# A change to a kernel

A Trainium2 kernel in raw Bass. Each change is traced through the code before it is run; then its result is given, and at the end why.

## The inputs

From the reference program:

~~~python
kernel_name = 'mk_early_fusion_embed_d1_tok_img256_r4_73974f'
~~~

The reference program's inputs, by name, type and shape:

~~~text
x: float32 [64, 64, 64, 3]
x_txt: int32 [64, 77]
L0_tok_fc0_w: float32 [3, 32]
L0_tok_fc0_b: float32 [32]
L0_tok_ln0_g: float32 [32]
L0_tok_ln0_b: float32 [32]
L0_tok_w1r: float32 [4, 32, 32, 12, 12]
L0_tok_w1i: float32 [4, 32, 32, 12, 12]
L0_tok_w2r: float32 [4, 32, 32, 12, 12]
L0_tok_w2i: float32 [4, 32, 32, 12, 12]
L0_tok_conv_w: float32 [4, 32, 32]
L0_tok_conv_b: float32 [4, 32]
L0_tok_ln_g: float32 [4, 32]
L0_tok_ln_b: float32 [4, 32]
L0_tok_fc1_w: float32 [32, 128]
L0_tok_fc1_b: float32 [128]
L0_tok_fc2_w: float32 [128, 64]
L0_tok_fc2_b: float32 [64]
L0_tok_fc3_w: float32 [64, 1]
L0_tok_fc3_b: float32 [1]
L0_txt_token_emb: float32 [8000, 64]
L0_txt_instr_emb: float32 [1024, 64]
L0_txt_arg_emb: float32 [1024, 64]
L0_txt_gamma: float32 [64]
L0_txt_beta: float32 [64]
L0_attn_W_qkv: float32 [192, 64]
L0_attn_W_proj: float32 [64, 64]
L0_attn_b_proj: float32 [64]
L0_attn_temperature: float32 [1]
L0_ffn_route_id: int32 [64]
L0_ffn_Wi: float32 [128, 64]
L0_ffn_bi: float32 [128]
L0_ffn_Wr: float32 [2, 16, 128, 128]
L0_ffn_br: float32 [2, 16, 128]
L0_ffn_Ws: float32 [2, 1, 128, 128]
L0_ffn_bs: float32 [2, 1, 128]
L0_ffn_Wo: float32 [64, 128]
L0_ffn_bo: float32 [64]
~~~

## The kernel

This version passes the check below. Parts that the changes do not touch are left out, as marked.

~~~python
import numpy as np
import concourse.bass as bass
from concourse import mybir
from contextlib import ExitStack
F32 = mybir.dt.float32
I32 = mybir.dt.int32
ALU = mybir.AluOpType
ACT = mybir.ActivationFunctionType
AX = mybir.AxisListType
IMGS, Y, X, C = 64, 64, 64, 32
PAIRS = IMGS // 2
KX, KYH = 12, 12
KY = 2 * KYH
MODES = KYH * KX
LAYERS = 4
CH = C // 2
STEM = 0
COUPLES = PAIRS // 2
TRIG = 2 * KX
# ... lines 20 to 25 left out
ROWBUFS = 4
# ... lines 27 to 30 left out
def waits_apart(eng, passed):
    eng.sem_inc(passed, 1)
# ... lines 33 to 49 left out
def token_network(nc, t, tokens):
    with ExitStack() as ctx:
        def sb(name, shape, dt=F32):
            return ctx.enter_context(nc.sbuf_tensor(name, shape, dt))
# ... lines 54 to 67 stand in the diff
        zt = [sb(f"zt{h}", [128, 2, 512]) for h in range(2)]
        var = [sb(f"var{u}", [128, 16]) for u in range(2)]
        rstd = [sb(f"rstd{u}", [128, 16]) for u in range(2)]
# ... lines 71 to 77 stand in the diff
        hst = [wsb[:, 16 * p:16 * p + 16].rearrange("p m s c -> p (m s c)") for p in range(2)]
        ident = sb("ident", [128, 128])
        d1 = sb("d1", [128, 2, 2 * KX, 2])
        cy = sb("cy", [128, KY])
        gbx = sb("gbx", [128, LAYERS, 2, C])
# ... lines 83 to 88 stand in the diff
        cb = sb("cb", [64, LAYERS, C])
        cbm = sb("cbm", [64, LAYERS])
        f0 = sb("f0", [128, C, 16])
# ... lines 92 to 94 left out
        fc1 = sb("fc1", [128, 128])
        fc1b = sb("fc1b", [128, 1])
# ... lines 97 to 115 left out
        ps = ctx.enter_context(nc.psum_tensor("ps", [128, 8, 512], F32))
# ... lines 117 to 129 left out
        passed = sem("passed")
        zeroed = sem("zeroed")
# ... lines 132 to 155 left out
        z_psr = sem("z_psr")
        zb_ready = [sem(f"zb_ready{c}") for c in range(2)]
        zl_psr = sem("zl_psr")
# ... lines 159 to 161 left out
        gt_in = [sem(f"gt_in{p}") for p in range(2)]
# ... lines 163 to 165 left out
        g_out = [sem(f"g_out{n}") for n in range(ROWBUFS)]
        gt_ready = sem("gt_ready")
# ... lines 168 to 178 left out
        tnorm = sem("tnorm")
        trstd_ready = sem("trstd_ready")
        txt_out = sem("txt_out")
# ... lines 182 to 188 stand in the diff
        NCONST = 16 * len(loads)
        NLATE = 16 * len(late_loads)
        def rank(s, g):
            return s * PAIRS + g
# ... lines 193 to 195 left out
        def stored(eng, s, r):
            if r >= ROWBUFS:
                eng.wait_ge(g_out[r % ROWBUFS], 32 * (KY // ROWBUFS * (s - 1) + r // ROWBUFS))
        def z_part(tile, c, n):
            return tile[0:64 + 2 * TRIG].rearrange("k e (c n) -> k c e n", n=16)[:, c:c + n]
        def z_part_last(tile, c, n):
            return tile[0:64 + 2 * TRIG].rearrange("k e (v c r) -> k c (e v) r", v=2, r=8)[:, c:c + n]
# ... lines 203 to 205 left out
        def _(sp):
            for dst, src in loads:
                sp.dma_start(dst[:], src[:]).then_inc(const_in, 16)
            sp.wait_ge(xin_ones, 2)
            def load_x(i, p):
                for u in range(2):
                    sp.dma_start(xin[p][64 * u:64 * u + 48], t["x"][bass.ds(2 * i + p, 1), u]
                                 .rearrange("a k j n -> (a k) j n")).then_inc(xin_in[p], 16)
            for p in range(2):
                load_x(0, p)
            for dst, src in late_loads:
# ... lines 217 to 223 stand in the diff
                    waits_apart(sp, passed)
                sp.dma_start(wsb[:, bass.ds(i * WCH, WCH)], t["w"][bass.ds(s, 1), :, bass.ds(i * WCH, WCH)]
                             .rearrange("a p m s c -> (a p) m s c")).then_inc(w_in, 16)
            def h_half(g, h):
                return h_dram[bass.ds(g, 1), :, 1024 * h:1024 * h + 1024].rearrange("a p n -> (a p) n")
            def store_h(s, g, h):
                sp.wait_ge(hc_ready, 4 * rank(s, g) + 2 * h + 2)
                waits_apart(sp, passed)
                sp.dma_start(h_half(g, h), ho[h][:].rearrange("p a n -> p (a n)")).then_inc(h_out[h], 16)
            def load_h(b, g, h):
                sp.dma_start(hc[b][:, 8 * h:8 * h + 8, :].rearrange("p a n -> p (a n)"), h_half(g, h)
# ... lines 235 to 243 stand in the diff
                    if p == 0 and h == 0:
                        load_w(0, i)
                    if h == 1 and (nxt := behind(i, p, 0, -4, 2)):
                        sp.wait_ge(main_ready, 2 * rank(0, g) + 2)
                        waits_apart(sp, passed)
# ... lines 249 to 252 left out
            def between(s, final):
                for h in range(2):
                    sp.wait_ge(h_out[h], 16 * PAIRS * s)
                waits_apart(sp, passed)
                for b in range(2 if final else 1):
                    for h in range(2):
                        load_h(b, b, h)
                for r in range(KY):
                    row = (s - 1) * KY + r
# ... lines 262 to 280 stand in the diff
                    g = 2 * i + p
                    if p == 0 and h == 0 and behind(i, p, h, 0, 2):
                        load_w(s, i)
                    if nxt := where(i, p, h, -2):
                        sp.wait_ge(main_ready, 2 * rank(s, g) + h + 1)
# ... lines 286 to 292 stand in the diff
                        for lag in (3, 2):
                            if c := where(i, p, h, lag):
                                store_h(s, *c)
                each_step(sp, step, 2, 2)
            def last_pass(s):
                between(s, True)
                def step(i, p, h):
# ... lines 300 to 306 stand in the diff
                        waits_apart(sp, passed)
                        load_h(p, *nxt)
                    if h == 0 and (c := behind(i, p, 1, 4, 2)):
                        n = 2 * c[0] + c[1]
                        sp.wait_ge(hst_ready, 2 * n + 2)
                        waits_apart(sp, passed)
                        for m in range(2):
                            for k in range(2):
                                for u in range(2):
                                    row = 32 * (2 * k + u)
                                    sp.dma_start(
                                        tokens[bass.ds(2 * n + m, 1)].rearrange("a y x -> (a y) x")[0:Y]
# ... lines 319 to 326 left out
            with sp.Fori(1, LAYERS) as s:
                layer_pass(s)
            last_pass(LAYERS)
# ... lines 330 to 333 left out
        def _(pe):
# ... lines 335 to 346 left out
            def widen(s, b, g, h):
                q = 2 * rank(s, g) + h
                pe.wait_ge(norm_ready, 2 * q if is_last(s) else 2 * q - 2)
                if h == 0:
                    if is_last(s):
                        pe.wait_ge(zl_ready, 8 * g + 8)
                    else:
                        for c in range(2):
                            pe.wait_ge(zb_ready[c], rank(s, g) - PAIRS + 1)
                for u in range(2):
                    k = slice(64 * u, 64 * u + 2 * TRIG)
                    nc.tensor.matmul(main_ps(s, h, u), ex[k], zb[b][k, h, :],
                                     start=True, stop=False, skip_group_check=True, tile_position=(64 * u, 0))
            def conv(s, b, g, h):
                if is_last(s):
                    pe.wait_ge(h_in[b][h], 16 * ((LAYERS - 1) * PAIRS * (1 - b) + (g - b) // 2 + 1) if isinstance(g, int)
                               else loaded_last(b, g))
                else:
                    pe.wait_ge(h_in[b][h], 16 * (rank(s, g) - PAIRS + 1))
                if isinstance(g, int) and g == 0 and h == 0:
                    pe.wait_ge(cw_ready, s)
                waits_apart(pe, passed)
                for r in range(8):
                    for u in range(2):
                        for m in range(2):
                            k = slice(64 * u, 64 * u + 64)
# ... lines 373 to 377 left out
            def modes(z, b, k, col):
                for c in range(2):
# ... lines 380 to 386 stand in the diff
                if first == 0:
                    pe.wait_ge(gt_ready, rank(s, g) - PAIRS + 1)
                    pe.wait_ge(x_ready, PAIRS * s if isinstance(g, int) and g < 3 else rank(s, g) - 2)
                    waits_apart(pe, passed)
                for k in range(first, end):
                    last = modes(z_mid, 0, k, k)
                if end == 16:
                    last.then_inc(z_psr, 1)
            def i1_last(b, g, h, e):
                if h == 0 and e == 0:
                    pe.wait_ge(gt_ready, rank(LAYERS, g) - PAIRS + 1)
                if isinstance(g, int):
                    at_least(pe, zl_ready, 8 * g + 4 * h + 2 * e)
                waits_apart(pe, passed)
                for k in range(4):
                    last = modes(z_last, b, 8 * h + 4 * e + k, k)
                last.then_inc(zl_psr, 1)
            def turn(s, b, g, h, k):
                n = 4 * rank(s, g) + 2 * h
# ... lines 406 to 410 left out
                for a in range(4):
                    src = hp[b][:, :, :, :, 8 * h + 4 * k + a].rearrange("p u c v -> p (u c v)")
                    last = nc.tensor.transpose(t_mid[:, 128 * a:128 * a + 128], src, ident[:])
                last.then_inc(t_ready, 1)
            def turn_last(g, h, k):
# ... lines 416 to 418 left out
                for a in range(4):
                    src = zt[h][:].rearrange("p u (n r) -> p (u n) r", r=8)[:, :, 2 * a + k]
                    last = nc.tensor.transpose(t_last[:, 128 * a:128 * a + 128], src, ident[:])
                last.then_inc(t_ready, 1)
            def f1(s, b, g, j):
                if j == 0 and s is STEM:
                    pe.wait_ge(norm_ready, 4 * g + 4)
                elif j == 0:
                    pe.wait_ge(hp_ready, 4 * rank(s, g) + 4)
# ... lines 428 to 437 left out
            def f2(s, b, g, m):
                if m == 0:
                    pe.wait_ge(a_ready, 4 * rank(s, g) + 4)
# ... lines 441 to 499 left out
            def mix(s):
                pe.wait_ge(x_ready, PAIRS * s)
                pe.wait_ge(w_cent, COUPLES * s)
                waits_apart(pe, passed)
                for r in range(KY):
                    row = (s - 1) * KY + r
                    if r >= ROWBUFS:
                        pe.wait_ge(gs_ready, row - ROWBUFS + 1)
                        waits_apart(pe, passed)
# ... lines 509 to 516 left out
                pe.wait_ge(gs_ready, KY * s)
            def fc1_rows(g, h, k):
                n = 4 * g + 2 * h + k
                pe.wait_ge(hc_ready, 4 * PAIRS * LAYERS + n + 1)
                at_least(pe, a2_ready, n)
                pe.wait_ge(zl_ready, batches_before(g, h, k))
                for y in range(4):
                    rows = slice(32 * y, 32 * y + 32)
# ... lines 525 to 583 left out
        def _(act):
            act.wait_ge(const_in, NCONST)
            act.wait_ge(consts_ready, CONSTS)
            def square(s, g, h, u):
# ... lines 588 to 590 left out
                if is_last(s):
                    dst = sql[u][:, :, 0:C, :].rearrange("p v c r -> p v (c r)")
                else:
                    dst = sq[u][:, 0:C, :].rearrange("p (v c) n -> p v (c n)", v=2)
                nc.scalar.activation(dst, main_ps(s, h, u).rearrange("p (v n) -> p v n", v=2), ACT.Square
                                     ).then_inc(sq_ready, 1)
            def gelu(s, g, h, u):
                if u == 0 and h == 0:
                    act.wait_ge(a_psr, 4 * rank(s, g))
                if u == 0 and h == 1:
                    act.wait_ge(t_ready, 4 * rank(s, g))
                act.wait_ge(zt_ready, 4 * (rank(s, g) - PAIRS) + 2 * h + u + 1)
                nc.scalar.activation(hp_unit(0, h, u), zt[h][:, u].rearrange("p (n r) -> p n r", r=8), ACT.Gelu
                                     ).then_inc(hp_ready, 1)
            def hc_copy(s, g, h, k):
                if k == 0:
                    at_least(act, h_out[h], 16 * rank(s, g))
                act.wait_ge(t_ready, 4 * rank(s, g) + 2 * h + k + 1)
                dst = ho[h][:, 4 * k:4 * k + 4].rearrange("p a n -> p (a n)")
                if s is STEM:
                    nc.scalar.activation(dst, t_mid, ACT.Identity, bias=stem_gb[:, 1:2], scale=stem_gb[:, 0:1]).then_inc(hc_ready, 1)
                else:
                    nc.scalar.copy(dst, t_mid).then_inc(hc_ready, 1)
# ... lines 614 to 616 left out
            def affine(g, h, k):
                act.wait_ge(t_ready, 4 * rank(LAYERS, g) + 2 * h + k + 1)
                nc.scalar.activation(ho[h][:, 4 * k:4 * k + 4].rearrange("p a n -> p (a n)"), t_last, ACT.Identity,
                                     bias=lnp[:, 1:2], scale=lnp[:, 0:1]).then_inc(hc_ready, 1)
            def a_copy(s, b, g, j):
                act.wait_ge(a_psr, 4 * rank(s, g) + j + 1)
                nc.scalar.copy(asb[b][:, :, 8 * j:8 * j + 8, :].rearrange("p x g s -> p g x s"),
                               a_ps.rearrange("p (g x s) -> p g x s", g=8, s=2)).then_inc(a_ready, 1)
            def z_copy(s, g):
                act.wait_ge(z_psr, rank(s, g) - PAIRS + 1)
                nc.scalar.copy(z_part(zb[0], CH, CH), z_mid[1][0:64 + 2 * TRIG].rearrange("k (c e n) -> k c e n", c=CH, e=2)
                               ).then_inc(zb_ready[1], 1)
            def x_copy(s, g):
                act.wait_ge(x_psr, rank(s, g) + 1)
                dst, src = xsb[:, :, bass.ds(2 * g, 2)], x_ps.rearrange("p (m k) -> p k m", m=2)
                if s is STEM:
# ... lines 633 to 646 stand in the diff
                    if behind(i, p, h, 0, 2):
                        square(STEM, g, h, 0)
                        square(STEM, g, h, 1)
# ... lines 650 to 662 left out
            def layer(s):
                def even(i, p):
# ... lines 665 to 671 left out
                    if here:
                        square(s, here[0], 0, 1)
                    if old:
# ... lines 675 to 688 stand in the diff
                        square(s, here[0], 1, 0)
                        square(s, here[0], 1, 1)
                    if old:
# ... lines 692 to 701 left out
            def conv_weights(s):
                act.wait_ge(main_ready, 2 * PAIRS * s)
                nc.scalar.copy(cwl[:], cw[:, bass.ds(s - 1, 1)].rearrange("p a n -> p (a n)")).then_inc(cw_ready, 1)
            def gelu1(g, h, k):
                act.wait_ge(f1_psr, 4 * g + 2 * h + k + 1)
                for u in range(2):
                    nc.scalar.activation(a1[:, 2 * u:2 * u + 2, :], f1_ps[:, 2 * u:2 * u + 2, :], ACT.Gelu, bias=fc1b[:]
# ... lines 709 to 727 left out
            stem()
            act.sem_inc(hp_ready, 4 * PAIRS)
            act.wait_ge(late_in, NLATE)
# ... lines 731 to 737 stand in the diff
            for h in range(2):
                act.wait_ge(h_out[h], 16 * PAIRS * LAYERS)
            last_pass(LAYERS)
        @block.vector
        def _(dve):
            def text_rows():
# ... lines 744 to 754 left out
                link(v.tensor_tensor(top[0][:, PAD:], add[0][:, PAD:], pos, ALU.mult))
# ... lines 756 to 761 left out
                for half in range(2):
                    k, r, w = TH * half, slice(64 * half, 64 * half + 64), TH if half == 0 else TXT - TH
                    for m, src in enumerate((state[r, k:k + w], add[b][r, PAD + k:PAD + k + w], args[r, k:k + w])):
                        v.tensor_copy(idx[r, m, 0:w], src).then_inc(idx_ready, 1)
# ... lines 766 to 782 left out
            def text_end(n):
                v, wide = nc.vector, [128, TH, 64]
                if n == 0:
                    dve.wait_ge(trstd_ready, 1)
                    v.tensor_tensor(emb[:], emb[:], tstat[:].unsqueeze(2).to_broadcast(wide), ALU.mult).then_inc(tnorm, 1)
                if n == 1:
                    dve.wait_ge(tnorm, TNORM - 2)
                    v.tensor_tensor(emb[:], emb[:], txt_gb[:, 0:1, :].to_broadcast(wide), ALU.mult).then_inc(tnorm, 1)
# ... lines 791 to 800 left out
            for n, (tile, mean, shape) in enumerate(small):
                nc.vector.tensor_reduce(mean, tile, axis=AX.X, op=ALU.add).then_inc(small_step, 1)
                dve.wait_ge(small_step, 2 * n + 1)
                nc.vector.tensor_scalar(mean, mean, 1.0 / C, None, ALU.mult).then_inc(small_step, 1)
# ... lines 805 to 811 left out
            nc.vector.tensor_scalar(stem_gb[:, 3:4], stem_gb[:, 3:4], float(Y * X), None, ALU.mult).then_inc(consts_ready, 1)
            for gain in (gbx[:, :, 0, :], lnp[:, 0:1], stem_gb[:, 0:1], stem_gb[:, 2:3]):
                nc.vector.tensor_scalar(gain, gain, float(np.sqrt(C)), None, ALU.mult).then_inc(consts_ready, 1)
            nc.vector.memset(ps[:, 5:7, :], 0.0).then_inc(consts_ready, 1)
            dve.wait_ge(consts_ready, CONSTS - 1)
            nc.vector.tensor_scalar(cb[:], cb[:], float(Y * X), None, ALU.mult).then_inc(consts_ready, 1)
            dve.wait_ge(consts_ready, CONSTS)
            def reduce(s, g, h, u):
                n = 4 * rank(s, g) + 2 * h + u
                dve.wait_ge(sq_ready, n + 1)
                if s is STEM:
                    at_least(dve, root_ready, 2 * g + h - 1)
                    dst, src = sums[h][:, u], sq[u][:].rearrange("p c n -> p n c")
                    nc.vector.tensor_reduce(dst, src, axis=AX.X, op=ALU.add).then_inc(var_ready, 1)
                    return
                at_least(dve, rstd_ready, n - 1)
                if is_last(s):
                    dst, src = var[u][:].rearrange("p (v r) -> p v r", v=2), sql[u][:].rearrange("p v c r -> p v r c")
                else:
                    dst, src = var[u][:], sq[u][:].rearrange("p c n -> p n c")
                nc.vector.tensor_reduce(dst, src, axis=AX.X, op=ALU.add).then_inc(var_ready, 1)
            def normalise(s, g, h, u):
                n = 4 * rank(s, g) + 2 * h + u
                dve.wait_ge(rstd_ready, n + 1)
                if is_last(s):
                    dve.wait_ge(t_ready, 2 * (2 * rank(s, g) + h) - 2)
                    by_px = lambda tile: tile.rearrange("p (v c r) -> p v c r", v=2, c=C)
                    scale = rstd[u][:].rearrange("p (v r) -> p v r", v=2).unsqueeze(2).to_broadcast([128, 2, C, 8])
                else:
                    at_least(dve, hp_ready, n - 3)
                    by_px = lambda tile: tile.rearrange("p (c n) -> p c n", c=C)
                    scale = rstd[u][:].unsqueeze(1).to_broadcast([128, C, 16])
                nc.vector.tensor_tensor(by_px(zt[h][:, u]), by_px(main_ps(s, h, u)), scale, ALU.mult).then_inc(norm_ready, 1)
            def stem_scale(g, h):
# ... lines 846 to 850 left out
                v.tensor_tensor(step[h][:], inv[h][:], inv[h][:], ALU.mult).then_inc(newton, 1)
                dve.wait_ge(newton, 4 * q + 2)
                v.scalar_tensor_tensor(step[h][:], step[h][:], -0.5, sums[h][:], ALU.mult, ALU.mult).then_inc(newton, 1)
                dve.wait_ge(newton, 4 * q + 3)
                v.scalar_tensor_tensor(inv[h][:], step[h][:], 1.5, inv[h][:], ALU.add, ALU.mult).then_inc(newton, 1)
            def stem_normalise(b, g, h, u):
# ... lines 857 to 860 left out
                nc.vector.tensor_tensor(hp[b][:, u, :, :, 8 * h:8 * h + 8],
                                        main_ps(STEM, h, u).rearrange("p (c v r) -> p c v r", v=2, r=8),
                                        inv[h][:, u].rearrange("p (v r) -> p v r", v=2).unsqueeze(1).to_broadcast([128, C, 2, 8]),
                                        ALU.mult).then_inc(norm_ready, 1)
            def channels(s, which):
                return gbx[:, bass.ds(s, 1), which, :].rearrange("p a c -> p (a c)")
            def gain(s, g, h, u):
                z = zt[h][:, u].rearrange("p (c n) -> p c n", c=C)
                dve.wait_ge(norm_ready, 4 * rank(s, g) + 2 * h + u + 1)
                nc.vector.tensor_tensor(z, z, channels(s, 0).unsqueeze(2).to_broadcast([128, C, 16]), ALU.mult
                                        ).then_inc(gain_ready, 1)
            def bias(s, g, h, u):
                z = zt[h][:, u].rearrange("p (c n) -> p c n", c=C)
                dve.wait_ge(gain_ready, 4 * rank(s, g) + 2 * h + u + 1)
                nc.vector.tensor_tensor(z, z, channels(s, 1).unsqueeze(2).to_broadcast([128, C, 16]), ALU.add
                                        ).then_inc(zt_ready, 1)
            def z_copy(s, g):
                dve.wait_ge(z_psr, rank(s, g) - PAIRS + 1)
                nc.vector.tensor_copy(z_part(zb[0], 0, CH), z_mid[0][0:64 + 2 * TRIG].rearrange("k (c e n) -> k c e n", c=CH, e=2)
                                      ).then_inc(zb_ready[0], 1)
            def z_copy_last(b, g, h, e):
                dve.wait_ge(zl_psr, 4 * g + 2 * h + e + 1)
                for c in range(2):
# ... lines 884 to 896 stand in the diff
                    dve.wait_ge(w_cent, COUPLES * s + i)
                nc.vector.tensor_reduce(wmean[:], wsb[:, bass.ds(i * WCH, WCH)],
# ... lines 899 to 955 left out
            def last_pass(s):
                def step(i, p, h):
# ... lines 958 to 962 left out
                    if c:
                        normalise(s, *c, 1)
# ... lines 965 to 971 stand in the diff
                        z_copy_last(1 - p, *nxt, 1)
                    if behind(i, p, h, 0, 2):
# ... lines 974 to 983 left out
                nc.vector.tensor_scalar(hst[b][:, 512 * h:512 * h + 512], f3_ps, fc3b[:], None, ALU.add).then_inc(hst_ready, 1)
            def mix(s):
# ... lines 986 to 993 stand in the diff
                        dc = gs[0][0:IMGS, :, 0, 0, :]
                        copy = nc.vector.tensor_tensor(dc, dc, cb[:, bass.ds(s - 1, 1), :]
                                                       .rearrange("p a (g c) -> p (a g) c", g=2), ALU.add)
                    copy.then_inc(gs_ready, 1)
            stem()
            dve.wait_ge(x_ready, PAIRS)
            nc.vector.tensor_scalar(xsb[:, 0, :], xsb[:, 0, :], stem_gb[:, 3:4], None, ALU.add).then_inc(dc_ready, 1)
            dve.sem_inc(gain_ready, 4 * PAIRS)
            text_norm()
            dve.wait_ge(late_in, NLATE)
            with dve.Fori(1, LAYERS) as s:
                mix(s)
# ... lines 1006 to 1021 stand in the diff
                pool.wait_ge(var_ready, 4 * rank(s, g) + 2 * h + u + 1)
                nc.gpsimd.tensor_tensor(rstd[u][:], var[u][:], mhalf[:], ALU.pow).then_inc(rstd_ready, 1)
            def w_centre(s, i):
                k = COUPLES * s + i
                chunk = wsb[:, bass.ds(i * WCH, WCH)]
# ... lines 1027 to 1029 left out
                waits_apart(pool, passed)
                nc.gpsimd.tensor_scalar(wmean[:], wmean[:], 1.0 / C, None, ALU.mult).then_inc(w_sub, 1)
# ... lines 1032 to 1035 left out
                waits_apart(pool, passed)
                nc.gpsimd.tensor_tensor(chunk[:, :, 0, :], chunk[:, :, 0, :], sgn[:].unsqueeze(2).to_broadcast([128, WCH, C]),
                                        ALU.mult).then_inc(w_cent, 1)
            def run_pass(s, final=False):
                def step(i, p, h):
                    if behind(i, p, h, 0, 2):
                        for u in range(2):
                            rstds(s, 2 * i + p, h, u)
                        if p == 0 and h == 1 and not final:
# ... lines 1045 to 1055 left out
            def gather(first, count):
                for k, c in [divmod(n, TH) for n in range(first, first + count)]:
                    dst = emb[:, c, :] if k == 0 else [tile[:, c - at.start, :] for at, tile in (rows1, rows2)[k - 1]
                                                       if at.start <= c < at.stop][0]
                    nc.gpsimd.indirect_dma_start(
                        out=dst, out_offset=None, in_=t[("token_emb", "instr_emb", "arg_emb")[k]],
                        in_offset=bass.IndirectOffsetOnAxis(ap=idx[:, k, c:c + 1], axis=0)).then_inc(gathered, 16)
            stem()
            pool.sem_inc(rstd_ready, 4 * PAIRS)
# ... lines 1065 to 1074 left out
def attention_and_experts(nc, t, tokens, out):
    with ExitStack() as ctx:
        def sb(name, shape, dt=F32):
            return ctx.enter_context(nc.sbuf_tensor(name, shape, dt))
        def sem(name):
            return ctx.enter_context(nc.semaphore(name))
# ... lines 1081 to 1127 left out
        ps = ctx.enter_context(nc.psum_tensor("pst", [128, 8, 512], F32))
# ... lines 1129 to 1190 left out
        def _(sp):
            for dst, name in loads:
                sp.dma_start(dst[:], t[name]).then_inc(t_const, 16)
# ... lines 1194 to 1200 left out
            for dst, name in expert_loads:
                sp.dma_start(dst[:], t[name]).then_inc(t_experts, 16)
            sp.wait_ge(t_setup, 4)
            def step(i, p, b):
                if b == 0 and at(i, p, 0, 0):
                    if not (isinstance(i, int) and i == 0):
                        sp.wait_ge(h1_ready, num(i, p) - 1)
                        waits_apart(sp, t_passed)
                    load(xr[p], i, p, xr_in[p])
                if b == 0 and at(i, p, 0, 0) and (c := at(i, p, 0, -6)):
                    sp.wait_ge(xn_ready, num(i, p) + 1)
                    waits_apart(sp, t_passed)
                    load(xs[p], c[0], c[1], xs_in[p])
                if b == 2 and (c := at(i, p, 0, 6)):
                    sp.wait_ge(fin_ready, num(c[0], c[1]) + 1)
                    waits_apart(sp, t_passed)
# ... lines 1217 to 1223 left out
        def _(pe):
# ... lines 1225 to 1227 left out
            def front1(i, p):
# ... lines 1229 to 1231 left out
                waits_apart(pe, t_passed)
# ... lines 1233 to 1249 left out
            def scores(i, p, b):
# ... lines 1251 to 1255 left out
                waits_apart(pe, t_passed)
                for h in range(2):
                    for m in range(2):
                        rows = slice(64 * h, 64 * h + 64)
# ... lines 1260 to 1284 left out
            def back_o(i, p):
                g = num(i, p)
                pe.wait_ge(osb_ready, g + 1)
                pe.wait_ge(q_ready, min(g + 3, PAIRS) if isinstance(g, int) else g + 3)
                waits_apart(pe, t_passed)
# ... lines 1290 to 1360 left out
        def _(act):
# ... lines 1362 to 1391 left out
            def oT_copy(i, p):
                act.wait_ge(oT_psr, num(i, p) + 1)
                nc.scalar.copy(oT[0:64].rearrange("d b n -> d (b n)"), fr_ps[0][0:64, 0:384]).then_inc(oT_ready, 1)
            def yT_copy(i, p):
                act.wait_ge(yT_psr, num(i, p) + 1)
                nc.scalar.copy(yT[0:64].rearrange("d b n -> d (b n)"), ff_ps[0:64, 0:384]).then_inc(yT_ready, 1)
# ... lines 1398 to 1436 left out
        def _(dve):
# ... lines 1438 to 1449 left out
            nc.vector.tensor_scalar(hmask[:], hmask[:], temp[:], None, ALU.mult).then_inc(t_setup, 1)
            def norm(x, n, sq, st, mu, va, chain, base, va_ready, g, free):
# ... lines 1452 to 1454 left out
                nc.vector.tensor_scalar(mu[:], st[:], 1.0 / 64, None, ALU.mult).then_inc(chain, 1)
# ... lines 1456 to 1459 left out
                nc.vector.tensor_tensor(sq[:], n[:], n[:], ALU.mult).then_inc(chain, 1)
                dve.wait_ge(chain, base + 4 * g + 4)
                nc.vector.tensor_reduce(va[:], sq[:], axis=AX.X, op=ALU.add).then_inc(va_ready, 1)
            def norm_end(n, rs, rs_ready, n_ready, g):
                dve.wait_ge(rs_ready, 2 * g + 2)
                nc.vector.tensor_tensor(n[:], n[:], rs[:].unsqueeze(2).to_broadcast([128, 3, 64]), ALU.mult).then_inc(n_ready, 1)
# ... lines 1466 to 1484 left out
            def o_norm(i, p):
# ... lines 1486 to 1491 left out
                nc.vector.tensor_tensor(osb[:].rearrange("p b (h d) -> p (b h) d", h=HEADS),
                                        sums[:, :, 0:HD], rden[:].unsqueeze(2).to_broadcast([128, 3 * HEADS, HD]),
                                        ALU.mult).then_inc(osb_ready, 1)
# ... lines 1495 to 1512 left out
            def final(i, p):
# ... lines 1514 to 1547 left out
        def _(pool):
            pool.wait_ge(t_setup, 6)
            def power(va, rs, va_ready, rs_ready, i, p):
                g = num(i, p)
                pool.wait_ge(va_ready, g + 1)
                waits_apart(pool, t_passed)
                nc.gpsimd.tensor_scalar(va[:], va[:], 1.0 / 64, EPS, ALU.mult, ALU.add).then_inc(rs_ready, 1)
                pool.wait_ge(rs_ready, 2 * g + 1)
                nc.gpsimd.tensor_tensor(rs[:], va[:], mh[:], ALU.pow).then_inc(rs_ready, 1)
            def keys(i, p, m):
# ... lines 1558 to 1562 left out
                nc.gpsimd.tensor_tensor(km[p][:, m], kT[:, m:m + 1, :].to_broadcast(wide), hmask[:].unsqueeze(2).to_broadcast(wide),
                                        ALU.mult).then_inc(km_ready, 1)
# ... lines 1565 to 1594 left out
def layouts(inp):
# ... lines 1596 to 1625 left out
    out["fc1_w"] = np.tile(f("L0_tok_fc1_w"), (4, 1))
# ... lines 1627 to 1640 left out
    rows = lambda a: np.concatenate([a, np.zeros((128 - len(a),) + a.shape[1:])])
# ... lines 1642 to 1652 left out
    for n, k in enumerate(("wq", "wk", "wv")):
        out[k] = np.tile(rows(f("L0_attn_W_qkv")[64 * n:64 * n + 64].T), (1, 1 if k == "wv" else 2))
    out["wp"] = rows(np.concatenate([f("L0_attn_W_proj").T, f("L0_attn_b_proj")[None]]))
    out["wi"] = rows(f("L0_ffn_Wi").T)
# ... lines 1657 to 1662 left out
    kx, n64 = np.arange(KX), np.arange(64)
# ... lines 1664 to 1666 left out
    d1 = np.zeros((2, 64, 2, 2, KX, 2))
    ex = np.zeros((2, KX, 2, 2, 64))
    weight = np.where(kx == 0, 1.0, 2.0)[:, None] / (64 * 64)
    for m in range(2):
        d1[m, :, 0, m, :, 0], d1[m, :, 0, m, :, 1] = np.cos(tx), -np.sin(tx)
# ... lines 1672 to 1684 stand in the diff
    import concourse.bacc as bacc
    from concourse.bass_utils import run_bass_kernel_spmd
    nc = bacc.Bacc("TRN2", target_bir_lowering=False, num_devices=1)
    arrays = {f"in_{k}": v for k, v in layouts(inputs).items()}
    t = {k[3:]: nc.dram_tensor(k, v.shape, mybir.dt.from_np(v.dtype), kind="ExternalInput").ap()
         for k, v in arrays.items()}
    out = nc.dram_tensor("out", [IMGS, TOK, 64], F32, kind="ExternalOutput").ap()
    tokens = nc.dram_tensor("tokens", [IMGS, TOK, 64], F32).ap()
# ... lines 1693 to 1696 left out
~~~

## The check

Each version is built for the chip and then run in the instruction-level simulator with its race detector on. The run must end, and the outputs must be finite and agree with the reference within bounds. A version can fail by a data race, a semaphore race, a deadlock, NaN or inf, wrong values, a read of memory that it has not written, or a refusal by the build. The simulator fills memory that was never written with NaN and refuses most reads of bytes that still belong to an earlier tile.

## Change 1, to the kernel above

~~~diff
--- before.py
+++ after.py
@@ -54,14 +54,15 @@
         def sem(name):
             return ctx.enter_context(nc.semaphore(name))
         h_dram = nc.dram_tensor("h_scratch", [PAIRS, 128, 16 * 128], F32).ap()
-        g_dram = nc.dram_tensor("g_scratch", [IMGS, KY, 2, 2, 6 * CH * 2], F32).ap()
+        g_dram = nc.dram_tensor("g_scratch", [KY, 2, IMGS, 2, 6 * CH * 2], F32).ap()
         wsb = sb("wsb", [128, MODES, 2, C])
         xsb = sb("xsb", [128, MODES, IMGS])
         hc = [sb(f"hc{p}", [128, 16, 128]) for p in range(2)]
         ho = [sb(f"ho{h}", [128, 8, 128]) for h in range(2)]
         hp = [sb(f"hp{p}", [128, 2, C, 2, 16]) for p in range(2)]
         zb = [sb(f"zb{p}", [128, 2, 512]) for p in range(2)]
-        gt = [sb(f"gt{p}", [128, 2, KX, 2, CH]) for p in range(2)]
+        gin = sb("gin", [128, 4, 2, KX // 2, CH])
+        gt = [sb(f"gt{p}", [128, CH, 4, 2, KX // 2]) for p in range(2)]
         asb = [sb(f"asb{p}", [128, 2 * KX, C, 2]) for p in range(2)]
         sq = [sb(f"sq{u}", [128, C + 1, 16]) for u in range(2)]
         sql = [sb(f"sql{u}", [128, 2, C + 1, 8]) for u in range(2)]
@@ -71,7 +72,7 @@
         mhalf = sb("mhalf", [128, 16])
         sums, root, inv, step = ([sb(f"{n}{h}", [128, 2, 16]) for h in range(2)] for n in ("sums", "root", "inv", "step"))
         wmean = sb("wmean", [128, WCH, 2])
-        gs = [sb(f"gs{n}", [2 * IMGS, 2, KX // 2, 2, CH]) for n in range(ROWBUFS)]
+        gs = [sb(f"gs{n}", [2 * IMGS, 2, 2, KX // 2, CH]) for n in range(ROWBUFS)]
         xin = [sb(f"xin{p}", [128, 2, 128]) for p in range(2)]
         a1 = sb("a1", [128, 4, 512])
         a2 = [sb(f"a2{k}", [128, 2, 512]) for k in range(2)]
@@ -83,6 +84,7 @@
         dyi = sb("dyi", [128, 2, 32])
         ex = sb("ex", [128, 128])
         sgn = sb("sgn", [128, 1])
+        side = sb("side", [128, 1])
         cw = sb("cw", [128, LAYERS, 2 * C])
         cwm = sb("cwm", [128, LAYERS, 2])
         cwl = sb("cwl", [128, 2 * C])
@@ -182,7 +184,7 @@
         block = ctx.enter_context(nc.Block())
         loads = [(f0, t["fc0"]), (cb, t["conv_b"]), (cw, t["conv_w"]), (gbx, t["gbx"]), (lnp, t["lnp"]), (stem_gb, t["stem_gb"]),
                  (ident, t["ident"]), (d1, t["d1"]), (cy, t["cy"])]
-        late_loads = [(dyi, t["dyi"]), (ex, t["ex"]), (sgn, t["sgn"]), (fc1, t["fc1_w"]), (fc1b, t["fc1_b"]),
+        late_loads = [(dyi, t["dyi"]), (ex, t["ex"]), (sgn, t["sgn"]), (side, t["side"]), (fc1, t["fc1_w"]), (fc1b, t["fc1_b"]),
                       (fc2, t["fc2_w"]), (fc2b, t["fc2_b"]), (fc3, t["fc3_w"]), (fc3b, t["fc3_b"])]
         CONSTS = 16
         TNORM = 16
@@ -217,7 +219,7 @@
                 sp.dma_start(dst[:], src[:]).then_inc(late_in, 16)
             for dst, name in ((state[:], "state"), (pos, "pos"), (txt_gb[:], "txt_gb")):
                 sp.dma_start(dst, t[name]).then_inc(txt_in, 16)
-            sp.wait_ge(zeroed, 2)
+            sp.wait_ge(zeroed, 1)
             def load_w(s, i):
                 if not (isinstance(i, int) and i == 0 and isinstance(s, int) and s == 0):
                     sp.wait_ge(w_cent, s * COUPLES + i)
@@ -235,9 +237,11 @@
                              ).then_inc(h_in[b][h], 16)
             def load_gt(b, g):
                 for c in range(2):
-                    sp.dma_start(gt[b][64 * c:64 * c + KY].rearrange("k m x s c -> k m (x s c)"),
-                                 g_dram[bass.ds(2 * g, 2), :, c].rearrange("m k b n -> k m (b n)")
-                                 ).then_inc(gt_in[b], 16)
+                    src = g_dram[:, c, bass.ds(2 * g, 2)].rearrange("k m b n -> k (m b n)")
+                    sp.dma_start(gin[64 * c:64 * c + KY].rearrange("k m s a c -> k (m s a c)"), src).then_inc(gt_in[b], 16)
+                    for n in range(2):
+                        sp.dma_start(gin[64 * c + 32:64 * c + 32 + KY, :, n].rearrange("k m a c -> k m (a c)"),
+                                     src.rearrange("k (m s n) -> k m s n", m=4, s=2)[:, :, 1 - n]).then_inc(gt_in[b], 16)
             def stem_step(i, p, h):
                 g = 2 * i + p
                 if behind(i, p, h, 0, 2):
@@ -262,19 +266,16 @@
                     sp.wait_ge(gs_ready, row + 1)
                     waits_apart(sp, passed)
                     for b in range(2):
-                        sp.dma_start(g_dram[:, r, :, b, :],
-                                     gs[r % ROWBUFS][64 * b:64 * b + IMGS].rearrange("i g x s c -> i g (x s c)")
+                        sp.dma_start(g_dram[r, :, :, b, :].rearrange("g i n -> i g n"),
+                                     gs[r % ROWBUFS][64 * b:64 * b + IMGS].rearrange("i g s a c -> i g (s a c)")
                                      ).then_inc(g_out[r % ROWBUFS], 16)
                 for n in range(ROWBUFS):
                     sp.wait_ge(g_out[n], 32 * (KY // ROWBUFS) * s)
                     waits_apart(sp, passed)
                 load_gt(0, 0)
-                if final:
-                    load_gt(1, 1)
-                else:
-                    sp.wait_ge(z_psr, (s - 1) * PAIRS + 1)
-                    waits_apart(sp, passed)
-                    load_gt(0, 1)
+                sp.wait_ge(gt_ready, (s - 1) * PAIRS + 1)
+                waits_apart(sp, passed)
+                load_gt(1 if final else 0, 1)
             def layer_pass(s):
                 between(s, False)
                 def step(i, p, h):
@@ -286,7 +287,7 @@
                         waits_apart(sp, passed)
                         load_h(0, *nxt)
                     if h == 1 and behind(i, p, h, 0, 2) and (nxt := where(i, p, 0, -4)):
-                        sp.wait_ge(z_psr, rank(s, g) + 1 - PAIRS + 1)
+                        sp.wait_ge(gt_ready, rank(s, g) + 1 - PAIRS + 1)
                         waits_apart(sp, passed)
                         load_gt(0, nxt[0])
                     if h == 0:
@@ -300,7 +301,7 @@
                     g = 2 * i + p
                     if behind(i, p, h, 0, 2) and (nxt := where(i, p, h, -4)):
                         if h == 0:
-                            sp.wait_ge(zl_psr, 4 * g + 4)
+                            sp.wait_ge(gt_ready, rank(s, g) + 1 - PAIRS + 1)
                             waits_apart(sp, passed)
                             load_gt(p, nxt[0])
                         sp.wait_ge(main_ready, 2 * rank(s, g) + h + 1)
@@ -380,7 +381,7 @@
                     for u in range(2):
                         rows = slice(64 * c, 64 * c + 64)
                         last = nc.tensor.matmul(z[c][64 * u:64 * u + 2 * TRIG, 32 * col:32 * col + 32],
-                                                gt[b][rows, :, :, :, k].rearrange("k m x s -> k (m x s)"), dyi[rows, u, :],
+                                                gt[b][rows, k].rearrange("k n s a -> k (n s a)"), dyi[rows, u, :],
                                                 start=True, stop=True, tile_position=(64 * c, 64 * u))
                 return last
             def i1(s, g, first, end):
@@ -633,14 +634,14 @@
                     nc.scalar.activation(dst, src, ACT.Copy, scale=stem_gb[:, 2:3]).then_inc(x_ready, 1)
                 else:
                     nc.scalar.copy(dst, src).then_inc(x_ready, 1)
-            def gt_part1(s, g, c):
-                if c == 0:
-                    act.wait_ge(gt_in[0], 32 * (rank(s, g) - PAIRS + 1))
-                src, dst = gt[0][64 * c:64 * c + KY], gt[0][64 * c + 32:64 * c + 32 + KY]
-                nc.scalar.copy(dst[:, :, :, 0, :], src[:, :, :, 1, :])
-                last = nc.scalar.mul(dst[:, :, :, 1, :], src[:, :, :, 0, :], -1.0)
-                if c == 1:
-                    last.then_inc(gt_ready, 1)
+            def coefficients(s, g, n):
+                if n == 0:
+                    act.wait_ge(gt_in[0], 96 * (rank(s, g) - PAIRS + 1))
+                dst, src = gt[0][:, :, :, n, :], gin[:, :, n].rearrange("k m a c -> k c m a")
+                if n == 0:
+                    nc.scalar.copy(dst, src)
+                else:
+                    nc.scalar.activation(dst, src, ACT.Copy, scale=side[:]).then_inc(gt_ready, 1)
             def stem():
                 def step(i, p, h):
                     g, t, old = 2 * i + p, where(i, p, h, 2), behind(i, p, h, 3, 2)
@@ -675,14 +676,14 @@
                         gelu(s, old[0], 1, 0)
                         hc_copy(s, old[0], 0, 0)
                     if here and nxt:
-                        gt_part1(s, nxt[0], 0)
+                        coefficients(s, nxt[0], 0)
                     if old:
                         gelu(s, old[0], 1, 1)
                         hc_copy(s, old[0], 0, 1)
                     if older:
                         x_copy(s, older[0])
                     if here and nxt:
-                        gt_part1(s, nxt[0], 1)
+                        coefficients(s, nxt[0], 1)
                 def odd(i, p):
                     here, old, nxt = (where(i, p, 0, lag) for lag in (0, 2, -2))
                     if here:
@@ -731,7 +732,7 @@
             with act.Fori(1, LAYERS) as s:
                 conv_weights(s)
                 for c in range(2):
-                    gt_part1(s, 0, c)
+                    coefficients(s, 0, c)
                 z_copy(s, 0)
                 layer(s)
             conv_weights(LAYERS)
@@ -884,13 +885,14 @@
                     nc.vector.tensor_copy(z_part_last(zb[b], CH * c + 8 * h + 4 * e, 4),
                                           z_last[c][0:64 + 2 * TRIG].rearrange("k (c n r) -> k c n r", c=4, r=8)
                                           ).then_inc(zl_ready, 1)
-            def gt_part1(b, g):
-                dve.wait_ge(gt_in[b], 16 * (g - b) + 32 + 32 * (LAYERS - 1) * PAIRS * (1 - b))
-                for c in range(2):
-                    src, dst = gt[b][64 * c:64 * c + KY], gt[b][64 * c + 32:64 * c + 32 + KY]
-                    nc.vector.tensor_copy(dst[:, :, :, 0, :], src[:, :, :, 1, :])
-                    last = nc.vector.tensor_scalar(dst[:, :, :, 1, :], src[:, :, :, 0, :], -1.0, None, ALU.mult)
-                last.then_inc(gt_ready, 1)
+            def coefficients(b, g):
+                dve.wait_ge(gt_in[b], 48 * (g - b) + 96 + 96 * (LAYERS - 1) * PAIRS * (1 - b))
+                for n in range(2):
+                    dst, src = gt[b][:, :, :, n, :], gin[:, :, n].rearrange("k m a c -> k c m a")
+                    if n == 0:
+                        nc.vector.tensor_copy(dst, src)
+                    else:
+                        nc.vector.tensor_scalar(dst, src, side[:], None, ALU.mult).then_inc(gt_ready, 1)
             def w_sum(s, i):
                 dve.wait_ge(w_in, 16 * (COUPLES * s + i + 1))
                 if not (isinstance(i, int) and i == 0 and s is STEM):
@@ -965,7 +967,7 @@
                     if nxt:
                         z_copy_last(1 - p, *nxt, 0)
                     if h == 1 and (soon := where(i, p, 0, -4)):
-                        gt_part1(p, soon[0])
+                        coefficients(p, soon[0])
                     if behind(i, p, h, 0, 2):
                         reduce(s, 2 * i + p, h, 0)
                     if nxt:
@@ -986,8 +988,8 @@
                 for r in range(KY):
                     stored(dve, s, r)
                     dve.wait_ge(mix_ready, (s - 1) * KY + r + 1)
-                    copy = nc.vector.tensor_copy(gs[r % ROWBUFS][:].rearrange("i g a s c -> i g (a s) c"),
-                                                 ps[:, r % ROWBUFS, 0:KX * C].rearrange("i (n g c) -> i g n c", g=2, c=CH))
+                    copy = nc.vector.tensor_copy(gs[r % ROWBUFS][:].rearrange("i g s a c -> i g s a c"),
+                                                 ps[:, r % ROWBUFS, 0:KX * C].rearrange("i (a s g c) -> i g s a c", s=2, g=2, c=CH))
                     if r == 0:
                         copy.then_inc(gs_part, 1)
                         dve.wait_ge(gs_part, s)
@@ -1006,16 +1008,15 @@
                 z_copy(s, 0)
                 layer(s)
             mix(LAYERS)
-            gt_part1(0, 0)
+            coefficients(0, 0)
             for h in range(2):
                 for e in range(2):
                     z_copy_last(0, 0, h, e)
-            gt_part1(1, 1)
+            coefficients(1, 1)
             last_pass(LAYERS)
         @block.gpsimd
         def _(pool):
-            for tile in gt:
-                nc.gpsimd.memset(tile[:], 0.0).then_inc(zeroed, 1)
+            nc.gpsimd.memset(gin[:], 0.0).then_inc(zeroed, 1)
             pool.wait_ge(const_in, NCONST)
             pool.wait_ge(consts_ready, CONSTS)
             def rstds(s, g, h, u):
@@ -1672,13 +1673,14 @@
         d1[m, :, 1, m, :, 0], d1[m, :, 1, m, :, 1] = -np.sin(tx), -np.cos(tx)
         ex[m, :, 0, m], ex[m, :, 1, m] = weight * np.cos(tx.T), -weight * np.sin(tx.T)
     out["d1"] = d1.reshape(128, 2, TRIG, 2)
-    ex = ex.reshape(2, KX // 2, 2, 2, 128).transpose(0, 2, 1, 3, 4).reshape(2 * TRIG, 128)
+    ex = ex.reshape(2, KX // 2, 2, 2, 128).transpose(0, 2, 3, 1, 4).reshape(2 * TRIG, 128)
     out["ex"] = np.tile(np.concatenate([ex, np.zeros((16, 128))]), (2, 1))
     by_y = lambda a: a.reshape(16, 2, 2, KY).transpose(1, 2, 0, 3).reshape(Y, KY)
     out["cy"] = np.concatenate([by_y(np.cos(ty)), by_y(np.sin(ty))])
     by_u = lambda a: np.concatenate([a.reshape(KY, 2, 8, 2, 2).transpose(0, 3, 1, 4, 2).reshape(KY, 2, 32), np.zeros((8, 2, 32))])
     out["dyi"] = np.tile(np.concatenate([by_u(np.cos(ty.T)), by_u(-np.sin(ty.T))]), (2, 1, 1))
     out["sgn"] = np.tile([1.0, -1.0], 2 * C)[:, None]
+    out["side"] = np.tile(np.repeat([1.0, -1.0], 32), 2)[:, None]
     out["ident"] = np.eye(128)
     return {k: np.ascontiguousarray(v, dtype=v.dtype if v.dtype.kind == "i" else np.float32) for k, v in out.items()}
 def kernel(**inputs):
~~~

### Trace

1. The hunks, in order.
 - `g_dram` becomes [KY, 2, IMGS, 2, 192]. `gin` [128,4,2,6,16] is new. `gt` becomes [128,16,4,2,6]. `gs` becomes g,s,a,c. `side` [128,1] is new and joins `late_loads`.
 - The wait on `zeroed` drops from 2 to 1. `load_gt` issues six DMAs into `gin`.
 - `between` stores `gs` in the new layout, and its second load waits on `gt_ready`. The layer and last passes also wait on `gt_ready` instead of `z_psr`/`zl_psr`.
 - The matmul in `modes` reads `gt[b][rows, k]`.
 - `coefficients` replaces `gt_part1` on Activation and Vector.
 - The `mix` copy has new patterns. The memset now covers `gin`.
 - The host table `ex` is permuted, and `side` is built.

2. Store layout. PSUM columns were (n g c) with n = 12, and are now read as (a s g c), so n = 2a+s. Input free steps for g,s,a,c are 16, 32, 64, 1 with counts 2, 2, 6, 16. The destination g,s,a,c is contiguous over 384. That is four free dims. Is this legal for a copy? The Trainium skill's SBUF page describes an operand as a start address with 4-D step/count pairs and a separate channel count, so four free dims fit. The output is fp32 in SBUF with one PSUM input. The bias slice `gs[0][0:IMGS, :, 0, 0, :]` picks s=0, a=0, the same element under either order.

3. DRAM layout. `g_dram[r, :, :, b, :]` turned to i g n is [64,2,192], and `gs` (s a c) is [64,2,192]. Two DMAs per row still give 32, so `32 * (KY // ROWBUFS) * s` holds.

4. Load. `src` for half c is [24, 2, 2, 192] merged to 768; the steps 384, 192, 1 are contiguous. It lands in `gin[64c:64c+24]` as (m b), s, a, c. The second pair writes rows 64c+32..64c+55, slot n, from slot 1-n, with shape [24,4,96] on both sides. The three regions per c are disjoint, so no write overlaps another.

5. Sign and values. The old upper rows held s0 = im and s1 = -re. Now upper slot 0 is im, copied. Upper slot 1 is re times `side`, which is +1 on 0..31, -1 on 32..63, then repeated. Lower slot 1 is im times +1. These equal the old values.

6. Matmul columns. `gt[b][rows, k]` is n,s,a with n = (image, b), 48 contiguous columns. `ex` reshaped is (m, a, b, s, 128) with kx = 2a+b, and transpose (0,2,3,1,4) gives m,b,s,a. That is the same order, so z rows and `ex` rows contract correctly.

7. Padding rows. Rows 24..31 and 56..63 of each half reach the K=64 matmul. `gt` is no longer zeroed; is it defined there? `coefficients` writes all 128 partitions of both slots from `gin`, whose padding comes from `memset(gin[:], 0.0).then_inc(zeroed, 1)`. SP waits `zeroed` 1 before any `load_gt`, and consumers wait on `gt_in`, so the order chains through. No NaN enters.

8. Counts. One `load_gt` gives 6*16 = 96. Activation at s=1, g=0 waits 96; g=31 waits 3072; layer 3, g=31 waits 9216. Vector with b=0, g=0 waits 96+9216, one load further. g=2 waits 192+9216. For b=1: g=1 waits 96, g=3 waits 192. Each load on a semaphore is issued only after the previous one was consumed, so no later DMA can fill an earlier count.

9. `gin` reuse. It is single, even in the last pass. Layer step g at h=1 waits `rank+1-PAIRS+1`, meaning pair g+1 is converted, then loads g+2. In the last pass, g=0 waits 98 (pair 1 converted) and loads 2; g=1 waits 99 and loads 3. `between` waits (s-1)*32+1 before pair 1. Across layers, does `load_gt(0,0)` follow the read for pair 31? `h_out` at 16*PAIRS*s depends on Activation's `hc_copy` of pair 31, which is issued after its coefficients. Activation is strict FIFO, so that read is finished. The n=0 read is covered by the n=1 increment for the same reason.

10. `gt` reuse, the removed guard. SP no longer waits `z_psr` before a load, so may Activation overwrite `gt[0]` while PE reads pair g? In the layer, `square(s, here[0], 0, 1)` comes before `coefficients(s, nxt[0], 0)`. That square needs `main_ps` of g, whose `widen` waits both `zb_ready` counts for g, and those follow `z_psr` for g. For the first pair, `z_copy(s, 0)` precedes `layer(s)`. The wait text of `square` in lines 588-590 is left out, but the square must follow its matmul in the passing code. At the next layer's pair 0, all of pair 31 has been squared. The printed chain closes it.

11. `gt` in the last pass. Vector's `coefficients(0, 0)` follows its own `z_copy` for layer 3, which waits `z_psr`. At step (g, h=1) Vector runs `z_copy_last(1 - p, *nxt, 0)` first, with nxt = (g+1, 1), waiting `zl_psr` at 4(g+1)+3. PE matmuls complete in order, so reads of `gt[p]` for pair g, ending at 4g+4, are over before `coefficients(p, soon[0])` writes g+2.

12. Deadlock. In layers, `gt_ready` for g+1 precedes `z_psr` for g+1, so the new wait is weaker. In the last pass SP at (g,0) needs Vector's conversion of g+1, done at step (g-1,1), or in the prologue for g=0. That depends on PE's third batch for pair g and on h of pair g-1, loaded by SP at step g-3 or earlier. Token stores behind the wait concern pair g-2, while Vector at that time needs only stores of older pairs. No cycle appears. The prologue converts 0, copies four times, then converts 1, and SP's wait for 97 is met by the first of these.

13. Operands and space. `side` is in `late_loads`, and `act.wait_ge(late_in, NLATE)` and the Vector wait precede its use; `NLATE` follows the list length. Copy with a [P,1] scale is already used with `stem_gb`. The conversion patterns have three free dims. SBUF grows by 3072 B plus a small tile; the printed tensors sum to roughly 190 KB, and the text tiles are left out, so no total can be formed.

14. Weighing. No fault was found. The riskiest access is the overwrite of `gt[0]` after the `z_psr` guard left SP; Activation's `square(s, here[0], 0, 1)`, behind `widen` and `zb_ready`, closes it. Remaining doubt lies in unseen space and in the four-dim copy. The forecast is a pass.

Verdict before the run: it passes the check (chance of passing: 86 in 100).

### Result

The version passed the check. It also gave the right result on a Trainium2 chip.

## Why change 1 passed

A near version failed with a data race:

~~~text
RaceCondition: Single-core race (core 0)
WRITE(gt0) without proper synchronization with prior op WRITE(gt0) which is Activation instruction #482, but this WRITE is only synchronized with Activation instructions through #480.
Prior Instruction I-7823 : ACT TensorCopy wait:S[gt_in0]>=R[Activation_tmp_7820] out=[dt.float32@gt0_set:[[768, 128], [12, 64], [1, 6]]] in=[dt.float32@gin_set:[[768, 128], [1, 16], [32, 24]]] 
Current Instruction I-7825 : ACT TensorCopy out=[dt.float32@gt0_set+24576:[[768, 24], [12, 64], [1, 6]]] in=[dt.float32@gin_set+16:[[768, 24], [1, 16], [32, 24]]] 
~~~

From that version to this one (the hunks that bear on the fault; 4 others are left out):

~~~diff
--- before.py
+++ after.py
@@ -62,5 +62,5 @@
         hp = [sb(f"hp{p}", [128, 2, C, 2, 16]) for p in range(2)]
         zb = [sb(f"zb{p}", [128, 2, 512]) for p in range(2)]
-        gin = sb("gin", [128, 2, KX, 2, CH])
+        gin = sb("gin", [128, 4, 2, KX // 2, CH])
         gt = [sb(f"gt{p}", [128, CH, 4, 2, KX // 2]) for p in range(2)]
         asb = [sb(f"asb{p}", [128, 2 * KX, C, 2]) for p in range(2)]
@@ -85,4 +85,5 @@
         ex = sb("ex", [128, 128])
         sgn = sb("sgn", [128, 1])
+        side = sb("side", [128, 1])
         cw = sb("cw", [128, LAYERS, 2 * C])
         cwm = sb("cwm", [128, LAYERS, 2])
@@ -184,5 +185,5 @@
         loads = [(f0, t["fc0"]), (cb, t["conv_b"]), (cw, t["conv_w"]), (gbx, t["gbx"]), (lnp, t["lnp"]), (stem_gb, t["stem_gb"]),
                  (ident, t["ident"]), (d1, t["d1"]), (cy, t["cy"])]
-        late_loads = [(dyi, t["dyi"]), (ex, t["ex"]), (sgn, t["sgn"]), (fc1, t["fc1_w"]), (fc1b, t["fc1_b"]),
+        late_loads = [(dyi, t["dyi"]), (ex, t["ex"]), (sgn, t["sgn"]), (side, t["side"]), (fc1, t["fc1_w"]), (fc1b, t["fc1_b"]),
                       (fc2, t["fc2_w"]), (fc2b, t["fc2_b"]), (fc3, t["fc3_w"]), (fc3b, t["fc3_b"])]
         CONSTS = 16
@@ -237,7 +238,9 @@
             def load_gt(b, g):
                 for c in range(2):
-                    sp.dma_start(gin[64 * c:64 * c + KY].rearrange("k m x s c -> k m (x s c)"),
-                                 g_dram[bass.ds(2 * g, 2), :, c].rearrange("m k b n -> k m (b n)")
-                                 ).then_inc(gt_in[b], 16)
+                    src = g_dram[:, c, bass.ds(2 * g, 2)].rearrange("k m b n -> k (m b n)")
+                    sp.dma_start(gin[64 * c:64 * c + KY].rearrange("k m s a c -> k (m s a c)"), src).then_inc(gt_in[b], 16)
+                    for n in range(2):
+                        sp.dma_start(gin[64 * c + 32:64 * c + 32 + KY, :, n].rearrange("k m a c -> k m (a c)"),
+                                     src.rearrange("k (m s n) -> k m s n", m=4, s=2)[:, :, 1 - n]).then_inc(gt_in[b], 16)
             def stem_step(i, p, h):
                 g = 2 * i + p
@@ -632,15 +635,12 @@
                 else:
                     nc.scalar.copy(dst, src).then_inc(x_ready, 1)
-            def coefficients(s, g, part):
-                rows = gin[:].rearrange("k m (b a) s c -> k s c (m b) a", a=KX // 2)
-                if part == 0:
-                    act.wait_ge(gt_in[0], 32 * (rank(s, g) - PAIRS + 1))
-                    for n in range(2):
-                        nc.scalar.copy(gt[0][:, :, :, n, :], rows[:, n])
-                src, dst = slice(64 * part, 64 * part + KY), slice(64 * part + 32, 64 * part + 32 + KY)
-                nc.scalar.copy(gt[0][dst, :, :, 0, :], rows[src, 1])
-                last = nc.scalar.mul(gt[0][dst, :, :, 1, :], rows[src, 0], -1.0)
-                if part == 1:
-                    last.then_inc(gt_ready, 1)
+            def coefficients(s, g, n):
+                if n == 0:
+                    act.wait_ge(gt_in[0], 96 * (rank(s, g) - PAIRS + 1))
+                dst, src = gt[0][:, :, :, n, :], gin[:, :, n].rearrange("k m a c -> k c m a")
+                if n == 0:
+                    nc.scalar.copy(dst, src)
+                else:
+                    nc.scalar.activation(dst, src, ACT.Copy, scale=side[:]).then_inc(gt_ready, 1)
             def stem():
                 def step(i, p, h):
@@ -887,13 +887,11 @@
                                           ).then_inc(zl_ready, 1)
             def coefficients(b, g):
-                rows = gin[:].rearrange("k m (b a) s c -> k s c (m b) a", a=KX // 2)
-                dve.wait_ge(gt_in[b], 16 * (g - b) + 32 + 32 * (LAYERS - 1) * PAIRS * (1 - b))
+                dve.wait_ge(gt_in[b], 48 * (g - b) + 96 + 96 * (LAYERS - 1) * PAIRS * (1 - b))
                 for n in range(2):
-                    nc.vector.tensor_copy(gt[b][:, :, :, n, :], rows[:, n])
-                for c in range(2):
-                    src, dst = slice(64 * c, 64 * c + KY), slice(64 * c + 32, 64 * c + 32 + KY)
-                    nc.vector.tensor_copy(gt[b][dst, :, :, 0, :], rows[src, 1])
-                    last = nc.vector.tensor_scalar(gt[b][dst, :, :, 1, :], rows[src, 0], -1.0, None, ALU.mult)
-                last.then_inc(gt_ready, 1)
+                    dst, src = gt[b][:, :, :, n, :], gin[:, :, n].rearrange("k m a c -> k c m a")
+                    if n == 0:
+                        nc.vector.tensor_copy(dst, src)
+                    else:
+                        nc.vector.tensor_scalar(dst, src, side[:], None, ALU.mult).then_inc(gt_ready, 1)
             def w_sum(s, i):
                 dve.wait_ge(w_in, 16 * (COUPLES * s + i + 1))
@@ -1683,4 +1681,5 @@
     out["dyi"] = np.tile(np.concatenate([by_u(np.cos(ty.T)), by_u(-np.sin(ty.T))]), (2, 1, 1))
     out["sgn"] = np.tile([1.0, -1.0], 2 * C)[:, None]
+    out["side"] = np.tile(np.repeat([1.0, -1.0], 32), 2)[:, None]
     out["ident"] = np.eye(128)
     return {k: np.ascontiguousarray(v, dtype=v.dtype if v.dtype.kind == "i" else np.float32) for k, v in out.items()}
~~~

The place that breaks most easily is the pair of unwaited writes to `gt[0]` inside Activation's `coefficients`. Here each call writes one slot, `dst, src = gt[0][:, :, :, n, :], ...`. In every group of 12 floats, n=0 covers 0..5 and n=1 covers 6..11, so no byte is written twice within a conversion.

The near version wrote both slots on all 128 partitions and then overwrote the upper rows: `nc.scalar.copy(gt[0][dst, :, :, 0, :], rows[src, 1])`. Its message shows this pair. I-7823 writes slot 0 on 128 partitions. I-7825 writes slot 0 at offset 24576, which is 32 × 768, so partition 32, over 24 partitions. Both are Activation instructions, and the later one is synchronized only through #480 while the earlier is #482. The rule comes from the message: issue order on Activation does not order two overlapping writes.

The swap now happens in the DMAs of `load_gt`, into `gin` rows disjoint from the direct load, and `side` supplies the sign in the same single write. Vector's `coefficients` changed likewise; its old form had the same overlap, but no printed run reached a report on it. The kernel before the change was safe because `gt_part1` wrote upper slots 0 and 1 once each and its DMA filled only the lower rows.

The trace in hindsight. The forecast was right. The trace did not reach the point that the near version shows: it never asked whether two writes of one conversion overlap in `gt`. Step 4 proved disjointness only for `gin`, and step 7 came closest with "writes all 128 partitions of both slots", without comparing the slots. Steps 8 to 11 settled the counts and reuse across pairs. Step 10 leaned on the left-out wait in `square`, step 11 on the left-out definition of `nxt`, and step 13 on an unseen space total. The pass settles the build doubts about space and the four-dim copy, and the chip run gave the right result.

To carry over. When a change rebuilds a tile with several instructions on one engine and no wait between them, intersect their output patterns pair by pair, partitions and free offsets both. On Activation or Vector, a whole-tile write followed by a patch of some rows needs a wait or an explicit drain, whereas writes that partition the tile do not.
